# A change to a kernel

A Trainium2 kernel in raw Bass. Each change is traced through the code before it is run; then its result is given, and at the end why.

## The inputs

The reference program's inputs, by name, type and shape:

~~~text
x: float32 [2, 32, 512]
ctx_4096: float32 [2, 512, 512]
mask_1x1xSxS2_ff0: float32 [1, 1, 32, 512]
L0_xattn_x1_scale: float32 [1]
L0_xattn_x1_zp: float32 [1]
L0_xattn_x2_scale: float32 [1]
L0_xattn_x2_zp: float32 [1]
L0_attn_w_q: float32 [512, 512]
L0_attn_w_k: float32 [512, 512]
L0_attn_w_v: float32 [512, 512]
L0_attn_w_o: float32 [512, 512]
L0_ffn_router_w: float32 [512, 16]
L0_ffn_router_b: float32 [16]
L0_ffn_router_bias: float32 [16]
L0_ffn_ew1: float32 [16, 512, 128]
L0_ffn_eb1: float32 [16, 128]
L0_ffn_ew2: float32 [16, 512, 128]
L0_ffn_eb2: float32 [16, 128]
L0_ffn_ew3: float32 [16, 128, 512]
L0_ffn_eb3: float32 [16, 512]
L0_ffn_sw1: float32 [512, 256]
L0_ffn_sb1: float32 [256]
L0_ffn_sw2: float32 [512, 256]
L0_ffn_sb2: float32 [256]
L0_ffn_sw3: float32 [256, 512]
L0_ffn_sb3: float32 [512]
L1_xattn_Wq: float32 [4096, 512]
L1_xattn_Wk: float32 [1024, 512]
L1_xattn_Wv: float32 [1024, 512]
L1_xattn_Wo: float32 [512, 4096]
L1_xattn_q_norm_w: float32 [128]
L1_xattn_k_norm_w: float32 [128]
L1_attn_Wq: float32 [512, 512]
L1_attn_bq: float32 [512]
L1_attn_Wk: float32 [512, 512]
L1_attn_bk: float32 [512]
L1_attn_Wv: float32 [512, 512]
L1_attn_bv: float32 [512]
L1_attn_Wo: float32 [512, 512]
L1_attn_bo: float32 [512]
L1_ffn_W: float32 [512, 512]
L1_ffn_b: float32 [512]
L1_ffn_A: float32 [64, 512]
L1_ffn_B: float32 [512, 64]
L1_ffn_gate_w: float32 [4, 512]
L1_ffn_gate_b: float32 [4]
~~~

## The kernel

This version passes the check below. Parts that the changes do not touch are left out, as marked.

~~~python
from contextlib import ExitStack
import numpy as np
import concourse.bass as bass
from concourse import mybir
F32 = mybir.dt.float32
F32R = mybir.dt.float32r
BF16 = mybir.dt.bfloat16
ALU = mybir.AluOpType
ACT = mybir.ActivationFunctionType
AX_X = mybir.AxisListType.X
P = 128
B, S, D = 2, 32, 512
T = B * S
CTX = 512
KC = D // P
NH, DK = 32, 16
DV = DK + 1
HPC = P // DK
E, INTER, GROUPS = 16, 128, 4
H, KVH, HD = 32, 8, 128
GH = H // KVH
LN_EPS = 1e-5
BIG = 1e30
RANKS = (8, 16, 32, 64)
THRESH4 = 4 * float(np.float32(0.001))
MAGIC = 1.5 * 2.0 ** 23
QMID = 128.0
C_ID, C_HM, C_T16, C_T4 = 0, 128, 136, 392
C_QW, C_KW, C_RB, C_RBIAS, C_GB, C_Q = 408, 409, 410, 426, 442, 446
C_N = 450
FB_EB, FB_SB, FB_SB3, FB_N = 0, 2048, 2304, 2816
L_AG, L_BT, L_ROWS, L_QKB, L_N = 0, 272, 784, 2320, 2832
SLOT = 2048
SLOTS = 5
(I_WK, I_WQ, I_WV, I_WO, I_W1A, I_W2A, I_SH, I_W1B, I_W2B, I_W3, I_SW3, I_XQ, I_XO) = (
    0, 1, 2, 3, 4, 6, 8, 9, 11, 13, 17, 18, 26)
ITEMS = 34
FILL = [("start", 4), ("start2", 4), ("start3", 4), ("quant", 4), ("quant2", 8), ("mix", 8), ("ln1", 1), ("heads", 3), ("soft1", 6), ("pv1", 3),
        ("ln2", 9), ("ln2b", 1), ("route", 0), ("ffn1", 2), ("ffn2", 0), ("ffn3", 3), ("ffn4", 2), ("ln3", 5), ("ln3b", 1), ("q0", 5), ("rest", 51), ("last", 4)]
WARM = [("first", 14), ("norm4", 11), ("turn4", 3), ("soft2", 8), ("pv2", 1), ("lo", 3), ("move", 2), ("norm5", 11), ("turn5", 3), ("rank", 2)]
UNITS, TILES = 32, 8
KUNITS = 16
K_FIRST = TILES
FILL_TO = {}
_n = 0
for _name, _k in FILL:
    FILL_TO[_name] = (_n, _n + _k)
    _n += _k
assert _n == 4 * UNITS
SEMS = """
# ... lines 51 to 54 left out
warm_ready dve_step const_ready scal_ready
var_ready rstd_ready xn_ready xnT_psum xT_ready
xq_ready xqT_psum xqT_ready ctx_aff q2_ready mix_done x_new
hk_ready hq_ready hkT_psum hqT_psum kbd_ready qT_sb vbd_zero vbd_ready s_done s_shift e_done pt_ready o_done ot_ready
router_done lg_ready re_done gate_ready gateT_psum gateT_ready
silu_in silu_done h_ready hT_psum hT_ready
qsq_done qms_ready rq_ready qn_ready qnT_psum qTx_ready
kv_unit_done kraw_ready kms_ready kms_eps rk_ready kn_ready kT_psum kT_ready v_ready
sx_done pmax_ready pexp_done pn_ready ptx_psum ptx_ready ox_done otx_ready
lq_done lk_done lv_done lqk_sb lv_sb vg_ready vg2_ones vg2_ready qd_psum kd_psum qd_ready kd_ready ls_done ls_shift le_done
at_ready lo_done lo_ready of_psum of_ready ly_done
xa_done ge_in ge_done xm_ready xmT_psum xmT_ready f_done fin_ready
""".split()
def build(nc, x_d, cst_d, fb_d, rw_d, ctx_d, kv_d, items_d, mask_d, late_d, l1w_d, out_d):
    with ExitStack() as ctx:
        def sb(name, shape, dt=F32):
            return ctx.enter_context(nc.sbuf_tensor(name, shape, dt))
        s = {name: ctx.enter_context(nc.semaphore(name)) for name in SEMS}
        ring = sb("ring", [P, SLOTS, SLOT])
        with nc.sbuf_tensor("cts", [P, 2, B, SLOT], F32R) as cts, nc.sbuf_tensor("wsp", [P, 2, 2, SLOT], F32R) as wsp:
# ... lines 75 to 77 left out
        V = sb("V", [P, 2, TILES, 512])
        r1 = sb("r1", [P, FB_N])
        r2 = sb("r2", [P, 3072])
        x = sb("x", [T, D])
# ... lines 82 to 85 left out
        kn = sb("kn", [P, 3, 512])
        nmask = kn[:, 2, :]
        sc = sb("sc", [P, 260])
        ps = ctx.enter_context(nc.psum_tensor("ps", [P, 8, 512], F32))
# ... lines 90 to 98 left out
        PIECES = [(("c", 0), 0, 512)] + [(("w", 0), 512 * kc, 512) for kc in range(KC)]
# ... lines 100 to 102 left out
        ACT_SPLIT_AFTER = {2: (8, 9, 10, 11), 4: (12,), 13: (13,), 18: (14,)}
        DVE_SPLIT_AFTER = {6: (12,), 13: (13,), 18: (14,)}
        l1w = [lastw[:, i, :].rearrange("p (k n) -> p k n", k=KC) for i in range(5)]
        otx = lastw[:, 5, :].rearrange("p (h t) -> p h t", t=T)
        late = lastw[:, 6:8, :].rearrange("p a n -> p (a n)")[:, 0:L_N]
# ... lines 108 to 111 left out
        kbd = r2[:, 0:2048].rearrange("p (b c h k) -> p b c h k", b=B, c=KC, h=HPC)
        vbd = r2[:, 2048:3072].rearrange("p (g e) -> p g e", e=64)
        xq, xqT = r1[0:T, 0:256].bitcast(BF16), r1[:, 256:384].bitcast(BF16).rearrange("p (k t) -> p k t", k=KC)
        onesb = r1[:, 384:400].bitcast(BF16)
        mixt = r1[0:T, 512:1024]
        fb = r1
        fa, fs, fh = r2[:, 0:512], r2[:, 512:1024], r2[:, 1024:1536]
        fhT = [r2[:, 1536 + 512 * i:2048 + 512 * i].rearrange("p (j h t) -> p j h t", j=4, h=2) for i in range(2)]
        fhTs = r2[:, 2560:2688].rearrange("p (h t) -> p h t", h=2)
        fss = r2[:, 2688:2816]
        fhs = r2[:, 2816:2944]
        gateT = r2[0:E, 2944:3008]
        qTx = r1[:, 0:2048].rearrange("p (g b n) -> p g b n", b=B, n=P)
        qsq, qn = r2[:, 0:512], [r2[:, 512:1024], r2[:, 1024:1536]]
        pb = [r2[:, 512 * i:512 * i + 512] for i in range(3)]
        ptb = [r2[:, 1536 + 512 * i:2048 + 512 * i] for i in range(2)]
        qd = r1[0:DK, 0:2048].rearrange("p (t n) -> p t n", n=NH)
        kd = r2[0:DK, 0:2048].rearrange("p (t n) -> p t n", n=NH)
        lq, lk = r1[:, 2048:2304], r1[:, 2304:2560]
        heads_out = r1[:, 0:256]
        lv, vg = kn[0:T, 0, :], kn[0:T, 1, :].rearrange("p (d t) -> p d t", t=32)
        vg2 = kn[:, 2, 0:16 * DV].rearrange("p (d t) -> p d t", t=16)
        lp, at = r2[:, 2048:2560], r2[:, 2560:3072]
        of = lastw[:, 5, 0:256].rearrange("p (i t) -> p i t", i=4)
        xm, xmT = lastw[0:T, 5, 256:320], lastw[0:T, 5, 320:384]
        SBANKS = (6, 0, 1)
        QPARTS = [(n, 8 * j, 8 * j + 8) for j, n in enumerate((3, 4, 5, 6))]
        KPARTS = [(7, 0, 8), (0, 8, 16), (1, 16, 24), (2, 24, 28), (3, 28, 32)]
        ident = cst[:, C_ID:C_ID + P]
        hmask = cst[:, C_HM:C_HM + HPC]
        st6, mv = sc[0:T, 0:6], sc[0:T, 6:8]
        ve, rstd = sc[0:T, 8:9], sc[0:T, 9:10]
        nhalf = sc[:, 10:14]
        r1s, r2s, off1, off2, sss, rsum, row = (sc[:, 14:15], sc[:, 15:16], sc[:, 16:17], sc[:, 17:18], sc[:, 18:19],
                                                sc[0:T, 19:20], sc[0:T, 20:21])
        rstd2 = sc[:, 9:10]
        nw = sc[:, 22:23]
        mx, sm, rc = sc[:, 24:40], sc[:, 40:56], sc[:, 56:72]
# ... lines 150 to 160 left out
        def bank(n):
            return ps[:, n, :]
        def halves(n, lo=0, w=256):
            return [ps[T * h:T * h + T, n, lo:lo + w] for h in range(2)]
        def slot(i):
            return ring[:, i % SLOTS, :]
        def key_of(u):
            return u - K_FIRST if 0 <= u - K_FIRST < KUNITS else None
        def value_of(u):
            return None if key_of(u) is not None else u if u < K_FIRST else u - KUNITS
        def turned(n):
            return key_of(n // 4 - 3) if n % 4 == 1 else None
        def ended(n0, n1):
            return [u for u in range(UNITS) if n0 <= 4 * u + 3 < n1]
        def kms_q(m):
            return sc[:, 112 + 4 * m:116 + 4 * m]
        def copy_qk(copy, eng, first):
            for dst, parts, psum, ready in ((qd, QPARTS, "qd_psum", "qd_ready"), (kd, KPARTS, "kd_psum", "kd_ready")):
                for j in range(first, len(parts), 2):
                    n, h0, h1 = parts[j]
                    eng.wait_ge(s[psum], j + 1)
                    copy(dst[:, :, h0:h1], ps[0:DK, n, 0:T * (h1 - h0)].rearrange("p (n t) -> p t n", t=T))\
                        .then_inc(s[ready], 1)
        def wait_low(eng, i):
            eng.wait_ge(s["low_done"], i + 1)
        block = ctx.enter_context(nc.Block())
        @block.sync
        def _(sp):
            def load_item(i):
                if i >= SLOTS:
                    sp.wait_ge(s["item_used"], i - SLOTS + 1)
                if i == SLOTS - 1:
                    sp.wait_ge(s["mix_done"], 1)
                sp.dma_start(slot(i), items_d[i]).then_inc(s[f"slot{i % SLOTS}"], 16)
            def load_raw(i):
                key, lo, n = PIECES[i]
                if key == ("w", 2):
                    wait_low(sp, 11)
                if key == ("w", 3):
                    sp.wait_ge(s["q2_ready"], B)
                sp.dma_start(raw[key][:, lo:lo + n], kv_d[key[1] + 2 * (key[0] == "w")][:, lo:lo + n])\
                  .then_inc(s[f"raw_in{i}"], 16)
# ... lines 203 to 230 left out
            for i in range(5):
                sp.dma_start(lastw[:, i, :], l1w_d[i]).then_inc(s[f"l1w_in{i}"], 16)
            sp.dma_start(late, late_d).then_inc(s["late_in"], 16)
            for i in range(ITEMS - 8 + SLOTS, ITEMS):
                load_item(i)
# ... lines 236 to 240 left out
        def _(pe):
            def fill(name):
                n0, n1 = FILL_TO[name]
                for n in range(n0, n1):
# ... lines 245 to 254 left out
                    if part == 0 and kc == 0 and tile:
                        wait_low(pe, 4 + tile)
                    if kc == 0 and tile == 0 and part:
                        wait_low(pe, 11 + part)
# ... lines 259 to 265 left out
                    if ki is not None:
# ... lines 267 to 271 left out
                        mm.then_inc(s["kT_psum"], 1)
            def warm(name, n, src=None):
                src = cst[:, 0:256].bitcast(BF16) if src is None else src
                for _ in range(dict(WARM)[name]):
                    pe.matmul(bank(n), src[:, 0:P], src, start=True, stop=True)
            def item(i):
                pe.wait_ge(s[f"slot{i % SLOTS}"], 16 * (i // SLOTS + 1))
            def turn_xn(n):
                pe.wait_ge(s["xn_ready"], n)
                for kc in range(KC):
                    mm = pe.transpose(ps[:, 5, T * kc:T * kc + T], xn[:, P * kc:P * kc + P], ident[0:T, 0:T])
                mm.then_inc(s["xnT_psum"], 1)
            def project(n, lhs, w, start=True, stop=True):
                for kc in range(KC):
                    for h in range(2):
                        mm = pe.matmul(halves(n)[h], lhs[:, kc, :], w[:, kc, 256 * h:256 * h + 256],
                                       start=(start and kc == 0), stop=(stop and kc == KC - 1), skip_group_check=True)
                return mm
# ... lines 290 to 315 left out
            for i, n in ((I_WK, 7), (I_WQ, 3)):
                item(i)
                project(n, xT, slot(i).rearrange("p (k n) -> p k n", k=KC)).then_inc(s["item_used"], 1)
            def turn_heads(src, ready, n, done):
                pe.wait_ge(s[ready], 1)
                for j in range(2):
                    mm = pe.transpose(ps[:, n, P * j:P * j + P], src[:, P * j:P * j + P], ident)
                mm.then_inc(s[done], 1)
            turn_heads(hk, "hk_ready", 4, "hkT_psum")
            item(I_WV)
# ... lines 326 to 366 left out
            def expert_in(i, n):
                for a in range(2):
                    item(i + a)
                    w = slot(i + a).rearrange("p (k h n) -> p k h n", k=2, h=2)
                    for k in range(2):
                        for h in range(2):
                            mm = pe.matmul(ps[T * h:T * h + T, n, :], xT[:, 2 * a + k, :], w[:, k, h, :],
                                           start=(a == 0 and k == 0), stop=(a == 1 and k == 1))
                    mm.then_inc(s["item_used"], 1)
# ... lines 376 to 389 left out
            fill("ffn2")
            def turn_h(src, n, w):
                pe.wait_ge(s["h_ready"], n)
                if n == 1:
                    pe.wait_ge(s["xT_ready"], 2)
                else:
                    pe.wait_ge(s["hT_ready"], n - 1)
                for j in range(w):
                    mm = pe.transpose(ps[:, 5, P * j:P * j + P], src[:, P * j:P * j + P], ident)
                mm.then_inc(s["hT_psum"], 1)
# ... lines 400 to 421 left out
            pe.wait_ge(s["gate_ready"], 1)
            pe.transpose(ps[0:E, 7, 256:256 + T], gate[0:T, :], ident[0:T, 0:T]).then_inc(s["gateT_psum"], 1)
            w3 = slot(I_SW3)
            for e in range(2):
# ... lines 426 to 437 left out
            def turn_q(m):
                pe.wait_ge(s["qn_ready"], m + 1)
                if m >= 1:
                    pe.wait_ge(s["qTx_ready"], 2 * m)
                for j in range(4):
                    mm = pe.transpose(ps[:, 5, P * j:P * j + P], qn[m % 2][:, P * j:P * j + P], ident)
                mm.then_inc(s["qnT_psum"], 1)
# ... lines 445 to 459 left out
            NU = KVH * B
            pe.wait_ge(s["kT_ready"], KUNITS)
            pe.wait_ge(s["qTx_ready"], 8)
            def out_heads(g):
                i = I_XO + g
                item(i)
                pe.wait_ge(s["otx_ready"], 2 * g + 2)
                w = slot(i).rearrange("p (j n) -> p j n", j=GH)
                for j in range(GH):
                    for h in range(2):
                        mm = pe.matmul(halves(7)[h], otx[:, GH * g + j, :], w[:, j, 256 * h:256 * h + 256],
                                       start=(g == 0 and j == 0), stop=(g == KVH - 1 and j == GH - 1),
                                       skip_group_check=True)
                mm.then_inc(s["item_used"], 1)
            for k in range(NU + 3):
# ... lines 475 to 493 left out
                if 0 <= u < NU:
# ... lines 495 to 500 left out
                                       ptb[u % 2][:, P * j:P * j + P], start=(j == 0), stop=(j == 3))
                    mm.then_inc(s["ox_done"], 1)
                if u >= 3 and u % 2 == 1:
                    out_heads(u // 2 - 1)
            out_heads(KVH - 1)
            warm("norm4", 6)
            turn_xn(4)
            warm("turn4", 6)
            pe.wait_ge(s["xT_ready"], 4)
            for n, i, done in ((0, 0, "lq_done"), (2, 2, "lv_done"), (1, 1, "lk_done")):
                pe.wait_ge(s[f"l1w_in{i}"], 16)
                project(n, xT, l1w[i]).then_inc(s[done], 1)
            for w, (src, parts, done) in enumerate(((lq, QPARTS, "qd_psum"), (lk, KPARTS, "kd_psum"))):
                pe.wait_ge(s["lqk_sb"], w + 1)
                if w == 1:
                    pe.wait_ge(s["lv_sb"], 1)
                for n, h0, h1 in parts:
                    if w == 1 and n == QPARTS[0][0]:
                        pe.wait_ge(s["qd_ready"], 4)
                    for j, hh in enumerate(range(h0 // 2, h1 // 2)):
                        mm = pe.transpose(ps[0:DK, n, P * j:P * j + P], src[:, DK * hh:DK * hh + DK], ident)
                    mm.then_inc(s[done], 1)
            pe.wait_ge(s["qd_ready"], 4)
            pe.wait_ge(s["kd_ready"], 5)
            for f in range(2):
                for tt in range(8):
                    for c in range(4):
                        t = 16 * c + 8 * f + tt
                        mm = pe.matmul(ps[S * c:S * c + S, 4 + f, NH * tt:NH * tt + NH], qd[:, t, :], kd[:, t, :],
                                       start=True, stop=True)
                mm.then_inc(s["ls_done"], 1)
            warm("soft2", 2)
            pe.wait_ge(s["vg2_ones"], 1)
            pe.wait_ge(s["vg2_ready"], 4)
            for f in range(2):
                pe.wait_ge(s["at_ready"], f + 1)
                for tt in range(8):
                    for c in range(4):
                        t = 8 * f + tt
                        mm = pe.matmul(ps[S * c:S * c + S, 6 + f, DV * tt:DV * tt + DV],
                                       at[NH * c:NH * c + NH, NH * t:NH * t + NH], vg2[NH * c:NH * c + NH, :, t],
                                       start=True, stop=True)
                mm.then_inc(s["lo_done"], 1)
                warm(("pv2", "lo")[f], 2)
            pe.wait_ge(s["lo_ready"], 2)
            for j in range(4):
                for c in range(4):
                    src = heads_out[S * c:S * c + S, :].rearrange("p (t i j) -> p j i t", i=4, j=4)[:, j]
                    dst = ps[S * j:S * j + S, c, 0:64].rearrange("p (i t) -> p i t", i=4)
                    mm = pe.matmul(dst, ident[S * c:S * c + S, S * c:S * c + S], src, start=True, stop=True)
            mm.then_inc(s["of_psum"], 1)
            pe.wait_ge(s["l1w_in3"], 16)
            warm("move", 5)
            pe.wait_ge(s["of_ready"], 1)
            project(4, of, l1w[3]).then_inc(s["ly_done"], 1)
            warm("norm5", 0)
            turn_xn(5)
            warm("turn5", 0)
            pe.wait_ge(s["xT_ready"], 5)
            for kc in range(KC):
# ... lines 561 to 566 left out
            pe.wait_ge(s["xm_ready"], 1)
            pe.transpose(ps[0:T, 2, 0:T], xm, ident[0:T, 0:T]).then_inc(s["xmT_psum"], 1)
            pe.wait_ge(s["xmT_ready"], 1)
            for h in range(2):
# ... lines 571 to 573 left out
        def _(dve):
            steps = [0]
            def link(ins):
                steps[0] += 1
                ins.then_inc(s["dve_step"], 1)
                dve.wait_ge(s["dve_step"], steps[0])
            def evac(name):
                for u in ended(*FILL_TO[name]):
                    v = key_of(u - 1)
                    if v is not None:
                        dve.wait_ge(s["rk_ready"], v + 1)
                        for g in range(4):
                            cols = kn[:, v % 3, HD * g:HD * g + HD]
                            ins = dve.tensor_scalar(cols, cols, rk[v % 2][:, g:g + 1], None, ALU.mult)
                        ins.then_inc(s["kn_ready"], 1)
                    for i in DVE_SPLIT_AFTER.get(u, ()):
                        split(i)
            def split(i):
                key, lo, n = PIECES[i]
                dve.wait_ge(s["high_done"], i + 1)
                hi, low = hi_lo[key]
                dve.tensor_tensor(low[:, lo:lo + n], raw[key][:, lo:lo + n], hi[:, lo:lo + n].bitcast(F32),
                                  ALU.subtract).then_inc(s["low_done"], 1)
            def normalise(n):
                link(dve.bn_stats(st6, x[:, :]))
                link(dve.bn_aggr(mv, st6))
                dve.tensor_scalar(ve, mv[:, 1:2], LN_EPS, None, ALU.add).then_inc(s["var_ready"], 1)
                dve.wait_ge(s["rstd_ready"], n + 1)
                ins = dve.tensor_scalar(xn[:, :], x[:, :], mv[:, 0:1], rstd, ALU.subtract, ALU.mult)
                if n:
                    ins.then_inc(s["xn_ready"], 1)
                else:
                    link(ins)
            def centre(n):
                link(dve.bn_stats(st6, x[:, :]))
                link(dve.bn_aggr(mv, st6))
                dve.tensor_scalar(ve, mv[:, 1:2], LN_EPS, None, ALU.add).then_inc(s["var_ready"], 1)
                dve.tensor_scalar(xn[:, :], x[:, :], mv[:, 0:1], None, ALU.subtract).then_inc(s["xn_ready"], 1)
                dve.wait_ge(s["rstd_ready"], n + 1)
                link(dve.tensor_copy(rstd2[T:P, :], rstd))
            def add_halves(n):
                a = dve.tensor_tensor(x[:, 0:256], halves(n)[0], x[:, 0:256], ALU.add)
                link(a)
                link(dve.tensor_tensor(x[:, 256:512], halves(n)[1], x[:, 256:512], ALU.add))
            dve.memset(kn[:, 0, 0:256], 1.0).then_inc(s["warm_ready"], 1)
            dve.memset(nhalf, -0.5).then_inc(s["const_ready"], 1)
            dve.memset(onesb, 1.0).then_inc(s["const_ready"], 1)
# ... lines 621 to 623 left out
            q = cst[:, C_Q:C_Q + 4]
            dve.tensor_copy(r1[0:T, 400:432].bitcast(BF16), ident[0:T, 0:T]).then_inc(s["const_ready"], 1)
            dve.reciprocal(r1s, q[:, 0:1])
            dve.reciprocal(r2s, q[:, 2:3]).then_inc(s["scal_ready"], 1)
# ... lines 628 to 659 left out
            for b in range(B):
                kTp = ps[:, 4, 0:256].rearrange("p (j h b k) -> p h j b k", j=2, h=2, b=B)[:, :, :, b, :]
                for c in range(KC):
                    ins = dve.tensor_tensor(kbd[:, b, c, :, :], kTp[:, c // 2, c % 2, :].unsqueeze(1).to_broadcast([P, HPC, S]),
                                            hmask.unsqueeze(2).to_broadcast([P, HPC, S]), ALU.mult)
                ins.then_inc(s["kbd_ready"], 1)
            evac("heads")
            s3 = bank(7).rearrange("p (g k) -> p g k", k=S)
# ... lines 668 to 670 left out
            link(dve.tensor_reduce(mx, s3, AX_X, ALU.max))
            dve.tensor_tensor(s3, s3, mx.unsqueeze(2).to_broadcast(wide), ALU.subtract).then_inc(s["s_shift"], 1)
            dve.wait_ge(s["e_done"], 1)
            link(dve.tensor_reduce(sm, e3, AX_X, ALU.add))
# ... lines 675 to 693 left out
            def top2(vals, n, tri, keep):
                a, b2 = pairs[:, 0:n, 0:n], pairs2[:, 0:n, 0:n]
                other, own = vals.unsqueeze(1).to_broadcast([P, n, n]), vals.unsqueeze(2).to_broadcast([P, n, n])
                dve.tensor_tensor(a, other, own, ALU.is_gt)
                link(dve.tensor_tensor(b2, other, own, ALU.is_equal))
                link(dve.tensor_tensor(b2, b2, tri, ALU.mult))
                link(dve.tensor_tensor(a, a, b2, ALU.add))
                link(dve.tensor_reduce(keep, a, AX_X, ALU.add))
                link(dve.tensor_scalar(keep, keep, 1.5, None, ALU.is_lt))
# ... lines 703 to 715 left out
            def inner(r):
                eb = fb[:, 1024 * r:1024 * r + 1024]
                dve.wait_ge(s["item_used"], (I_W1A, I_W1B)[r] + 2)
                dve.tensor_tensor(fa, bank(3), eb[:, 0:512], ALU.add).then_inc(s["silu_in"], 1)
            def gated(r):
                eb = fb[:, 1024 * r:1024 * r + 1024]
                dve.wait_ge(s["item_used"], (I_W2A, I_W2B)[r] + 2)
                link(dve.tensor_tensor(bank(4), bank(4), eb[:, 512:1024], ALU.add))
                dve.wait_ge(s["silu_done"], (1, 3)[r])
                if r == 1:
                    dve.wait_ge(s["hT_psum"], 1)
                for j in range(4):
                    ins = dve.scalar_tensor_tensor(fh[:, P * j:P * j + P], fs[:, P * j:P * j + P],
                                                   gsel[:, 4 * r + j:4 * r + j + 1], bank(4)[:, P * j:P * j + P],
                                                   ALU.mult, ALU.mult)
                ins.then_inc(s["h_ready"], 1)
            dve.wait_ge(s["fb_in"], 16)
            evac("route")
# ... lines 734 to 753 left out
            for m in range(4):
# ... lines 755 to 760 left out
                dve.tensor_tensor(qn[m % 2].rearrange("p (g d) -> p g d", d=HD),
                                  bank((3, 4, 6, 7)[m]).rearrange("p (g d) -> p g d", d=HD),
                                  kms_q(m).unsqueeze(2).to_broadcast([P, 4, HD]), ALU.mult).then_inc(s["qn_ready"], 1)
            evac("q0")
            evac("rest")
# ... lines 766 to 768 left out
            NU = KVH * B
            def out_copy(u):
                g, b = u // B, u % B
                dve.wait_ge(s["ox_done"], u + 1)
                dve.tensor_copy(otx[:, GH * g:GH * g + GH, S * b:S * b + S],
                                ps[:, 3 + u % 2, 0:P].rearrange("p (h t) -> p h t", h=GH)).then_inc(s["otx_ready"], 1)
            for u in range(NU + 2):
# ... lines 776 to 781 left out
                if u == 0:
                    evac("last")
                if u >= 1 and u <= NU:
                    v = u - 1
                    dve.wait_ge(s["pexp_done"], v + 1)
                    link(dve.reciprocal(prc[:, v:v + 1], psm[:, v:v + 1]))
                    dve.tensor_scalar(pb[v % 3], pb[v % 3], prc[:, v:v + 1], None, ALU.mult).then_inc(s["pn_ready"], 1)
                if u >= 4:
                    out_copy(u - 4)
            for u in range(NU - 2, NU):
                out_copy(u)
            dve.wait_ge(s["item_used"], ITEMS)
            add_halves(7)
            centre(4)
            dve.wait_ge(s["late_in"], 16)
            qkb = late[:, L_QKB:L_QKB + 512]
            rows = late[0:T, L_ROWS:L_ROWS + 1536]
            dve.wait_ge(s["lq_done"], 1)
            dve.scalar_tensor_tensor(lq, ps[:, 0, 0:256], rstd2, qkb[:, 0:256], ALU.mult, ALU.add)\
               .then_inc(s["lqk_sb"], 1)
            dve.wait_ge(s["lv_done"], 1)
            for h in range(2):
                ins = dve.scalar_tensor_tensor(lv[:, 256 * h:256 * h + 256], halves(2)[h], rstd2[T * h:T * h + T, :],
                                               rows[:, 256 * h:256 * h + 256], ALU.mult, ALU.add)
            ins.then_inc(s["lv_sb"], 1)
            dve.wait_ge(s["lv_sb"], 1)
            dve.transpose(kn[0:T, 1, :], lv).then_inc(s["vg_ready"], 1)
            dve.wait_ge(s["lk_done"], 1)
            dve.scalar_tensor_tensor(lk, ps[:, 1, 0:256], rstd2, qkb[:, 256:512], ALU.mult, ALU.add)\
               .then_inc(s["lqk_sb"], 1)
            copy_qk(dve.tensor_copy, dve, 1)
            half = [P, 8, S]
            for f in range(2):
                cols = slice(256 * f, 256 * f + 256)
                lp3 = lp[:, cols].rearrange("p (g k) -> p g k", k=S)
                dve.wait_ge(s["ls_done"], f + 1)
                s3 = bank(4 + f)[:, 0:256].rearrange("p (g k) -> p g k", k=S)
                m = mx[:, 8 * f:8 * f + 8]
                link(dve.tensor_reduce(m, s3, AX_X, ALU.max))
                dve.tensor_tensor(lp3, s3, m.unsqueeze(2).to_broadcast(half), ALU.subtract).then_inc(s["ls_shift"], 1)
            for f in range(2):
                cols = slice(256 * f, 256 * f + 256)
                dve.wait_ge(s["le_done"], f + 1)
                link(dve.scalar_tensor_tensor(lp[:, cols], bank(4 + f)[:, 0:256], THRESH4, lp[:, cols],
                                              ALU.is_gt, ALU.mult))
                dve.transpose(at[:, cols], lp[:, cols]).then_inc(s["at_ready"], 1)
            for f in range(2):
                dve.wait_ge(s["lo_done"], f + 1)
                o3 = bank(6 + f)[:, 0:8 * DV].rearrange("p (t d) -> p t d", d=DV)
                link(dve.reciprocal(rc[:, 8 * f:8 * f + 8].unsqueeze(2), o3[:, :, DK:DV]))
                dve.tensor_tensor(heads_out[:, P * f:P * f + P].rearrange("p (t d) -> p t d", d=DK), o3[:, :, 0:DK],
                                  rc[:, 8 * f:8 * f + 8].unsqueeze(2).to_broadcast([P, 8, DK]), ALU.mult)\
                   .then_inc(s["lo_ready"], 1)
            link(dve.tensor_tensor(x[:, :], x[:, :], rows[:, 512:1024], ALU.add))
            dve.wait_ge(s["ly_done"], 1)
            add_halves(4)
            centre(5)
            before = sc[0:T, 72:80]
            dve.memset(before[:, 0:1], 0.0)
            link(dve.tensor_tensor(x[:, :], x[:, :], rows[:, 1024:1536], ALU.add))
            dve.wait_ge(s["xa_done"], 1)
            link(dve.scalar_tensor_tensor(gsc, ps[0:T, 4, 64:68], rstd, cst[0:T, C_GB:C_GB + 4], ALU.mult, ALU.add))
            dve.tensor_reduce(rz[0:T, 0:1], gsc, AX_X, ALU.max, negate=True).then_inc(s["ge_in"], 1)
            dve.wait_ge(s["ge_done"], 1)
            top, inv, f = rz[0:T, 1:2], rz[0:T, 2:3], lg[0:T, 0:8]
            dve.tensor_copy(before[:, 1:2], ge[:, 0:1])
            dve.tensor_tensor(before[:, 2:4], ge[:, 0:1].to_broadcast([T, 2]), ge[:, 1:2].to_broadcast([T, 2]), ALU.max)
            link(dve.tensor_reduce(top, ge, AX_X, ALU.max))
            dve.tensor_tensor(before[:, 4:8], before[:, 2:3].to_broadcast([T, 4]), ge[:, 2:3].to_broadcast([T, 4]), ALU.max)
            link(dve.reciprocal(inv, top))
            link(dve.scalar_tensor_tensor(f, before, top, top.to_broadcast([T, 8]), ALU.is_lt, ALU.mult))
            dve.scalar_tensor_tensor(xm.rearrange("p (i j) -> p i j", j=8),
                                     ps[0:T, 4, 0:64].rearrange("p (i j) -> p i j", j=8), inv,
                                     f.unsqueeze(2).to_broadcast([T, 8, 8]), ALU.mult, ALU.mult)\
               .then_inc(s["xm_ready"], 1)
            dve.wait_ge(s["xmT_psum"], 1)
# ... lines 858 to 864 left out
        def _(act):
            def evac(name):
                n0, n1 = FILL_TO[name]
                for n in range(n0, n1):
                    u = n // 4
                    ki = turned(n)
                    if ki is not None:
                        act.wait_ge(s["kT_psum"], ki + 1)
                        g, b, c = 4 * (ki // TILES), ki % TILES // 4, ki % 4
                        act.activation(kT[:, g:g + 4, b, P * c:P * c + P],
                                       bank(2).rearrange("p (g n) -> p g n", g=4), ACT.Copy).then_inc(s["kT_ready"], 1)
                    if n % 4 != 3:
                        continue
                    act.wait_ge(s["kv_unit_done"], u + 1)
                    k = key_of(u)
                    if k is not None:
                        if k >= 3:
                            act.wait_ge(s["kT_psum"], k - 2)
                        act.activation(kn[:, k % 3, :], bank(u % 2), ACT.Copy).then_inc(s["kraw_ready"], 1)
                        act.wait_ge(s["kraw_ready"], k + 1)
                        if k >= 2:
# ... lines 886 to 888 left out
                        for g in range(4):
                            head = slice(HD * g, HD * g + HD)
                            ins = act.activation(ksq[:, head], kn[:, k % 3, head], ACT.Square,
                                                 scale=float(HD ** -0.5), accum_out=kms[k % 2][:, g:g + 1])
                        ins.then_inc(s["kms_ready"], 1)
                    else:
                        v = value_of(u)
# ... lines 896 to 899 left out
            def split(i):
                key, lo, n = PIECES[i]
                act.wait_ge(s[f"raw_in{i}"], 16)
                if key[0] == "w" and key[1] >= 2:
                    act.wait_ge(s["kv_unit_done"], TILES * (key[1] - 1))
                act.activation(hi_lo[key][0][:, lo:lo + n], raw[key][:, lo:lo + n], ACT.Copy)\
                   .then_inc(s["high_done"], 1)
            def copy_xT(n):
                act.wait_ge(s["xnT_psum"], n)
                act.activation(xT[:, :, :], ps[:, 5, 0:256].rearrange("p (k t) -> p k t", k=KC), ACT.Copy)\
                   .then_inc(s["xT_ready"], 1)
# ... lines 911 to 914 left out
            def affine(b):
                act.wait_ge(s[f"ctx_in{b}"], 16)
                act.activation(ctxn[:, 4 * b:4 * b + 4, :], ctxn[:, 4 * b:4 * b + 4, :], ACT.Identity,
                               bias=cst[:, C_Q + 3:C_Q + 4], scale=r2s).then_inc(s["ctx_aff"], 1)
            evac("start")
            evac("start2")
# ... lines 921 to 932 left out
            act.wait_ge(s["item_used"], I_WQ + 1)
            act.activation(hq, ps[:, 3, 0:256], ACT.Copy).then_inc(s["hq_ready"], 1)
            act.wait_ge(s["hqT_psum"], 1)
            act.activation(qTs.rearrange("p (h j) t -> p h j t", h=2),
                           ps[:, 5, 0:256].rearrange("p (j h t) -> p h j t", j=2, h=2), ACT.Copy).then_inc(s["qT_sb"], 1)
            act.wait_ge(s["item_used"], I_WV + 1)
            act.wait_ge(s["vbd_zero"], 1)
# ... lines 940 to 944 left out
            act.wait_ge(s["s_shift"], 1)
            act.activation(bank(3), bank(7), ACT.Exp, scale=0.25).then_inc(s["e_done"], 1)
            evac("soft1")
            act.wait_ge(s["o_done"], 1)
            act.activation(ots, ps[:, 4, 0:256].rearrange("p (c t) -> p c t", c=KC), ACT.Copy).then_inc(s["ot_ready"], 1)
            evac("pv1")
            evac("ln2")
# ... lines 952 to 954 left out
            act.activation(re, lg, ACT.Exp, bias=rz[:, 0:1], accum_out=rz[:, 1:2]).then_inc(s["re_done"], 1)
            def copy_hT(n, dst, w):
                act.wait_ge(s["hT_psum"], n)
                act.activation(dst, ps[:, 5, 0:w], ACT.Copy).then_inc(s["hT_ready"], 1)
            evac("route")
            act.wait_ge(s["silu_in"], 1)
# ... lines 961 to 973 left out
            act.wait_ge(s["gateT_psum"], 1)
            act.activation(gateT, ps[0:E, 7, 256:256 + T], ACT.Copy).then_inc(s["gateT_ready"], 1)
            evac("ln3")
            copy_xT(3)
            evac("ln3b")
            def copy_qT(m):
                act.wait_ge(s["qnT_psum"], m + 1)
                for a in range(2):
                    act.activation(qTx[:, 4 * a + m].rearrange("p b (j t) -> p b j t", j=GH),
                                   bank(5).rearrange("p (j a b t) -> p a b j t", j=GH, a=2, b=B)[:, a], ACT.Copy,
                                   scale=nw).then_inc(s["qTx_ready"], 1)
            for m in range(4):
                act.wait_ge(s["item_used"], I_XQ + 2 * m + 2)
# ... lines 987 to 995 left out
            NU = KVH * B
            for u in range(NU + 2):
                if u < NU:
                    act.wait_ge(s["pmax_ready"], u + 1)
                    act.activation(pb[u % 3], pb[u % 3], ACT.Exp, bias=pmx[:, u:u + 1], scale=-1.0,
                                   accum_out=psm[:, u:u + 1]).then_inc(s["pexp_done"], 1)
                if u == 0:
                    evac("last")
                if u >= 2:
                    v = u - 2
                    act.wait_ge(s["ptx_psum"], v + 1)
                    if v >= 2:
                        act.wait_ge(s["ox_done"], v - 1)
                    act.activation(ptb[v % 2], bank((2, 5)[v % 2]), ACT.Copy).then_inc(s["ptx_ready"], 1)
            copy_xT(4)
            copy_qk(lambda out, src: act.activation(out, src, ACT.Copy), act, 0)
            for f in range(2):
                act.wait_ge(s["ls_shift"], f + 1)
                act.activation(lp[:, 256 * f:256 * f + 256], lp[:, 256 * f:256 * f + 256], ACT.Exp, scale=0.25)\
                   .then_inc(s["le_done"], 1)
            act.wait_ge(s["of_psum"], 1)
            act.activation(of.rearrange("p i (c t) -> p i c t", c=4),
                           ps[:, 0:4, 0:64].rearrange("p c (i t) -> p i c t", i=4), ACT.Copy)\
               .then_inc(s["of_ready"], 1)
            copy_xT(5)
# ... lines 1021 to 1023 left out
        def _(pool):
            def evac(name):
                for u in ended(*FILL_TO[name]):
                    k = key_of(u)
                    if k is not None:
                        pool.wait_ge(s["kms_ready"], k + 1)
                        pool.tensor_scalar(kms[k % 2], kms[k % 2], LN_EPS, None, ALU.add).then_inc(s["kms_eps"], 1)
                        pool.wait_ge(s["kms_eps"], k + 1)
                        if k >= 2:
                            pool.wait_ge(s["kn_ready"], k - 1)
                        pool.tensor_tensor(rk[k % 2], kms[k % 2], nhalf, ALU.pow).then_inc(s["rk_ready"], 1)
            def rsqrt_var(n):
                pool.wait_ge(s["var_ready"], n + 1)
                pool.tensor_tensor(rstd, ve, nhalf[0:T, 0:1], ALU.pow).then_inc(s["rstd_ready"], 1)
            pool.memset(vbd, 0.0).then_inc(s["vbd_zero"], 1)
            pool.wait_ge(s["const_ready"], 1)
            rsqrt_var(0)
            rsqrt_var(1)
# ... lines 1042 to 1049 left out
            for m in range(4):
                pool.wait_ge(s["qms_ready"], m + 1)
                pool.tensor_tensor(kms_q(m), kms_q(m), nhalf, ALU.pow).then_inc(s["rq_ready"], 1)
            evac("q0")
            evac("rest")
            evac("last")
            rsqrt_var(4)
            pool.memset(vg2[:, DK, :], 1.0).then_inc(s["vg2_ones"], 1)
            pool.wait_ge(s["vg2_ones"], 1)
            pool.wait_ge(s["vg_ready"], 1)
            for c in range(4):
                tb, th = c // 2, c % 2
                pool.tensor_copy(vg2[S * c:S * c + S, 0:DK, :], vg[S * tb:S * tb + S, :, 16 * th:16 * th + 16])\
                    .then_inc(s["vg2_ready"], 1)
            rsqrt_var(5)
def kernel(**inputs):
    import concourse.bacc as _bacc
    from concourse.bass_utils import run_bass_kernel_spmd as _run
    i = {k: np.asarray(v) for k, v in inputs.items()}
    f32 = np.float32
    def chunks(w, n=P):
        return w.reshape(-1, n, w.shape[1]).transpose(1, 0, 2)
    def rep(v, n=P):
        return np.broadcast_to(v.reshape(1, -1), (n, v.size))
    x_d = i["x"].reshape(T, D)
    ctx = i["ctx_4096"]
    ctx_d = ctx.reshape(B, KC, P, D).transpose(2, 0, 1, 3).reshape(P, B * KC, D)
    tri = lambda n: rep(np.tril(np.ones((n, n), f32), -1))
    cst_d = np.concatenate([
        np.eye(P, dtype=f32), np.kron(np.eye(HPC, dtype=f32), np.ones((DK, 1), f32)), tri(16), tri(4),
# ... lines 1080 to 1082 left out
    ], axis=1)
    wkT, wvT = i["L1_xattn_Wk"].T, i["L1_xattn_Wv"].T
    tiles = [chunks(c.T).reshape(P, KC, 4, P).transpose(0, 2, 1, 3).reshape(P, SLOT) for c in ctx]
    parts = (wvT[:, :512], wkT[:, :512], wkT[:, 512:], wvT[:, 512:])
# ... lines 1087 to 1102 left out
    items += list(i["L1_xattn_Wo"].T.reshape(KVH, GH, HD, D).transpose(0, 2, 1, 3).reshape(KVH, P, SLOT))
    items_d = np.stack(items)
    eb = np.stack([i[f"L0_ffn_eb{n}"].reshape(2, 2, 512) for n in (1, 2)])
    sbs = np.stack([i[f"L0_ffn_sb{n}"].reshape(2, INTER) for n in (1, 2)])
    fb_d = np.concatenate([
        np.repeat(eb.transpose(2, 1, 0, 3).reshape(2, 2048), T, axis=0),
        np.repeat(sbs.transpose(1, 0, 2).reshape(2, 256), T, axis=0), rep(i["L0_ffn_sb3"])], axis=1)
    rw_d = chunks(i["L0_ffn_router_w"]).reshape(P, 64)
    mask_d = i["mask_1x1xSxS2_ff0"].reshape(S, CTX)
    by_d = lambda w: w.reshape(2, 16, DK, -1).transpose(2, 1, 0, 3).reshape(D, -1)
    lwo = i["L1_attn_Wo"].T.reshape(2, 16, 4, 4, D).transpose(3, 1, 0, 2, 4).reshape(P, SLOT)
    l1w_d = np.stack([chunks(i["L1_attn_Wq"].T).reshape(P, SLOT), chunks(i["L1_attn_Wk"].T).reshape(P, SLOT),
                      chunks(by_d(i["L1_attn_Wv"]).T).reshape(P, SLOT), lwo, chunks(i["L1_ffn_W"].T).reshape(P, SLOT)])
    ag = chunks(np.concatenate([i["L1_ffn_A"].T, i["L1_ffn_gate_w"].T], axis=1)).reshape(P, 272)
    bt = np.concatenate([i["L1_ffn_B"].T, np.zeros((P - 64, D), f32)])
    qkb = np.concatenate([np.repeat(i[f"L1_attn_b{n}"].reshape(2, 256), T, axis=0) for n in "qk"], axis=1)
    late_d = np.concatenate([ag, bt, rep(by_d(i["L1_attn_bv"])), rep(i["L1_attn_bo"]), rep(i["L1_ffn_b"]), qkb], axis=1)
    nc = _bacc.Bacc("TRN2", target_bir_lowering=False, num_devices=1)
    arrays, args = {}, []
    for name, a in (("x", x_d), ("cst", cst_d), ("fb", fb_d), ("rw", rw_d), ("ctx", ctx_d), ("kv", kv_d),
                    ("items", items_d), ("mask", mask_d), ("late", late_d), ("l1w", l1w_d)):
        a = np.ascontiguousarray(a)
        arrays[f"in_{name}"] = a
        args.append(nc.dram_tensor(f"in_{name}", a.shape, mybir.dt.from_np(a.dtype), kind="ExternalInput").ap())
    out = nc.dram_tensor("out_latents", (T, D), F32, kind="ExternalOutput").ap()
    build(nc, *args, out)
    r = _run(nc, [arrays], core_ids=[0])
    return r.results[0]["out_latents"].reshape(B, S, D)
~~~

## The check

Each version is built for the chip and then run in the instruction-level simulator with its race detector on. The run must end, and the outputs must be finite and agree with the reference within bounds. A version can fail by a data race, a semaphore race, a deadlock, NaN or inf, wrong values, a read of memory that it has not written, or a refusal by the build. The simulator fills memory that was never written with NaN and refuses most reads of bytes that still belong to an earlier tile. The race detector takes semaphore waits and drains, with what follows from them, as order. Queue order serves between TensorE's matmuls and transposes, except in the row-tile case below; on another engine it does not order a compute instruction's write after an earlier compute instruction's read, whatever the distance. It also counts as data races, when nothing orders them, two engines on one PSUM bank and 32-partition quadrant, reads included; two matmuls from different row tiles of one tiling mode into one bank and quadrant; and two Pool instructions in which different Q7 cores both read or both write the same 16 partitions, the cores being counted from each operand's start partition. A wait on an engine's compute instruction covers its earlier compute instructions. Most reads of SBUF or PSUM bytes last written under another tensor's name are refused, padding included.

## Change 1, to the kernel above

~~~diff
--- before.py
+++ after.py
@@ -29,7 +29,7 @@
 C_QW, C_KW, C_RB, C_RBIAS, C_GB, C_Q = 408, 409, 410, 426, 442, 446
 C_N = 450
 FB_EB, FB_SB, FB_SB3, FB_N = 0, 2048, 2304, 2816
-L_AG, L_BT, L_ROWS, L_QKB, L_N = 0, 272, 784, 2320, 2832
+L_AG, L_BT, L_BV, L_ROWS, L_QKB, L_N = 0, 272, 784, 800, 1824, 2336
 SLOT = 2048
 SLOTS = 5
 (I_WK, I_WQ, I_WV, I_WO, I_W1A, I_W2A, I_SH, I_W1B, I_W2B, I_W3, I_SW3, I_XQ, I_XO) = (
@@ -37,7 +37,7 @@
 ITEMS = 34
 FILL = [("start", 4), ("start2", 4), ("start3", 4), ("quant", 4), ("quant2", 8), ("mix", 8), ("ln1", 1), ("heads", 3), ("soft1", 6), ("pv1", 3),
         ("ln2", 9), ("ln2b", 1), ("route", 0), ("ffn1", 2), ("ffn2", 0), ("ffn3", 3), ("ffn4", 2), ("ln3", 5), ("ln3b", 1), ("q0", 5), ("rest", 51), ("last", 4)]
-WARM = [("first", 14), ("norm4", 11), ("turn4", 3), ("soft2", 8), ("pv2", 1), ("lo", 3), ("move", 2), ("norm5", 11), ("turn5", 3), ("rank", 2)]
+WARM = [("first", 14), ("norm4", 11), ("turn4", 3), ("soft2", 10), ("pv2", 1), ("lo", 3), ("move", 2), ("norm5", 11), ("turn5", 3), ("rank", 2)]
 UNITS, TILES = 32, 8
 KUNITS = 16
 K_FIRST = TILES
@@ -61,7 +61,7 @@
 qsq_done qms_ready rq_ready qn_ready qnT_psum qTx_ready
 kv_unit_done kraw_ready kms_ready kms_eps rk_ready kn_ready kT_psum kT_ready v_ready
 sx_done pmax_ready pexp_done pn_ready ptx_psum ptx_ready ox_done otx_ready
-lq_done lk_done lv_done lqk_sb lv_sb vg_ready vg2_ones vg2_ready qd_psum kd_psum qd_ready kd_ready ls_done ls_shift le_done
+lq_done lk_done lv_done lqk_turned lv_sb vg_ready vg2_ones vg2_ready qd_ready kd_ready ls_done ls_shift le_done
 at_ready lo_done lo_ready of_psum of_ready ly_done
 xa_done ge_in ge_done xm_ready xmT_psum xmT_ready f_done fin_ready
 """.split()
@@ -125,9 +125,9 @@
         qsq, qn = r2[:, 0:512], [r2[:, 512:1024], r2[:, 1024:1536]]
         pb = [r2[:, 512 * i:512 * i + 512] for i in range(3)]
         ptb = [r2[:, 1536 + 512 * i:2048 + 512 * i] for i in range(2)]
-        qd = r1[0:DK, 0:2048].rearrange("p (t n) -> p t n", n=NH)
-        kd = r2[0:DK, 0:2048].rearrange("p (t n) -> p t n", n=NH)
-        lq, lk = r1[:, 2048:2304], r1[:, 2304:2560]
+        qd = r1[:, 0:1024].rearrange("p (t n) -> p t n", n=NH)
+        kd = r2[:, 0:1024].rearrange("p (t n) -> p t n", n=NH)
+        lq, lk = (r1[:, 1024 + 512 * i:1536 + 512 * i].rearrange("p (n e) -> p n e", e=32) for i in range(2))
         heads_out = r1[:, 0:256]
         lv, vg = kn[0:T, 0, :], kn[0:T, 1, :].rearrange("p (d t) -> p d t", t=32)
         vg2 = kn[:, 2, 0:16 * DV].rearrange("p (d t) -> p d t", t=16)
@@ -135,8 +135,6 @@
         of = lastw[:, 5, 0:256].rearrange("p (i t) -> p i t", i=4)
         xm, xmT = lastw[0:T, 5, 256:320], lastw[0:T, 5, 320:384]
         SBANKS = (6, 0, 1)
-        QPARTS = [(n, 8 * j, 8 * j + 8) for j, n in enumerate((3, 4, 5, 6))]
-        KPARTS = [(7, 0, 8), (0, 8, 16), (1, 16, 24), (2, 24, 28), (3, 28, 32)]
         ident = cst[:, C_ID:C_ID + P]
         hmask = cst[:, C_HM:C_HM + HPC]
         st6, mv = sc[0:T, 0:6], sc[0:T, 6:8]
@@ -174,13 +172,8 @@
             return [u for u in range(UNITS) if n0 <= 4 * u + 3 < n1]
         def kms_q(m):
             return sc[:, 112 + 4 * m:116 + 4 * m]
-        def copy_qk(copy, eng, first):
-            for dst, parts, psum, ready in ((qd, QPARTS, "qd_psum", "qd_ready"), (kd, KPARTS, "kd_psum", "kd_ready")):
-                for j in range(first, len(parts), 2):
-                    n, h0, h1 = parts[j]
-                    eng.wait_ge(s[psum], j + 1)
-                    copy(dst[:, :, h0:h1], ps[0:DK, n, 0:T * (h1 - h0)].rearrange("p (n t) -> p t n", t=T))\
-                        .then_inc(s[ready], 1)
+        def side(x3, h, t0=0, t1=S):
+            return x3[T * h:T * h + T, t0:t1].rearrange("p t (n i) -> p t n i", i=2)
         def wait_low(eng, i):
             eng.wait_ge(s["low_done"], i + 1)
         block = ctx.enter_context(nc.Block())
@@ -507,29 +500,19 @@
             turn_xn(4)
             warm("turn4", 6)
             pe.wait_ge(s["xT_ready"], 4)
-            for n, i, done in ((0, 0, "lq_done"), (2, 2, "lv_done"), (1, 1, "lk_done")):
+            for n, i, done in ((0, 0, "lq_done"), (1, 1, "lk_done"), (2, 2, "lv_done")):
                 pe.wait_ge(s[f"l1w_in{i}"], 16)
                 project(n, xT, l1w[i]).then_inc(s[done], 1)
-            for w, (src, parts, done) in enumerate(((lq, QPARTS, "qd_psum"), (lk, KPARTS, "kd_psum"))):
-                pe.wait_ge(s["lqk_sb"], w + 1)
-                if w == 1:
-                    pe.wait_ge(s["lv_sb"], 1)
-                for n, h0, h1 in parts:
-                    if w == 1 and n == QPARTS[0][0]:
-                        pe.wait_ge(s["qd_ready"], 4)
-                    for j, hh in enumerate(range(h0 // 2, h1 // 2)):
-                        mm = pe.transpose(ps[0:DK, n, P * j:P * j + P], src[:, DK * hh:DK * hh + DK], ident)
-                    mm.then_inc(s[done], 1)
-            pe.wait_ge(s["qd_ready"], 4)
-            pe.wait_ge(s["kd_ready"], 5)
+            pe.wait_ge(s["qd_ready"], 1)
+            pe.wait_ge(s["kd_ready"], 2)
             for f in range(2):
                 for tt in range(8):
                     for c in range(4):
-                        t = 16 * c + 8 * f + tt
-                        mm = pe.matmul(ps[S * c:S * c + S, 4 + f, NH * tt:NH * tt + NH], qd[:, t, :], kd[:, t, :],
+                        rows, t = slice(S * (c // 2), S * (c // 2) + DK), 16 * (c % 2) + 8 * f + tt
+                        mm = pe.matmul(ps[S * c:S * c + S, 4 + f, NH * tt:NH * tt + NH], qd[rows, t, :], kd[rows, t, :],
                                        start=True, stop=True)
                 mm.then_inc(s["ls_done"], 1)
-            warm("soft2", 2)
+            warm("soft2", 3)
             pe.wait_ge(s["vg2_ones"], 1)
             pe.wait_ge(s["vg2_ready"], 4)
             for f in range(2):
@@ -541,7 +524,7 @@
                                        at[NH * c:NH * c + NH, NH * t:NH * t + NH], vg2[NH * c:NH * c + NH, :, t],
                                        start=True, stop=True)
                 mm.then_inc(s["lo_done"], 1)
-                warm(("pv2", "lo")[f], 2)
+                warm(("pv2", "lo")[f], 3)
             pe.wait_ge(s["lo_ready"], 2)
             for j in range(4):
                 for c in range(4):
@@ -795,21 +778,15 @@
             centre(4)
             dve.wait_ge(s["late_in"], 16)
             qkb = late[:, L_QKB:L_QKB + 512]
-            rows = late[0:T, L_ROWS:L_ROWS + 1536]
-            dve.wait_ge(s["lq_done"], 1)
-            dve.scalar_tensor_tensor(lq, ps[:, 0, 0:256], rstd2, qkb[:, 0:256], ALU.mult, ALU.add)\
-               .then_inc(s["lqk_sb"], 1)
-            dve.wait_ge(s["lv_done"], 1)
-            for h in range(2):
-                ins = dve.scalar_tensor_tensor(lv[:, 256 * h:256 * h + 256], halves(2)[h], rstd2[T * h:T * h + T, :],
-                                               rows[:, 256 * h:256 * h + 256], ALU.mult, ALU.add)
-            ins.then_inc(s["lv_sb"], 1)
-            dve.wait_ge(s["lv_sb"], 1)
-            dve.transpose(kn[0:T, 1, :], lv).then_inc(s["vg_ready"], 1)
-            dve.wait_ge(s["lk_done"], 1)
-            dve.scalar_tensor_tensor(lk, ps[:, 1, 0:256], rstd2, qkb[:, 256:512], ALU.mult, ALU.add)\
-               .then_inc(s["lqk_sb"], 1)
-            copy_qk(dve.tensor_copy, dve, 1)
+            rows = late[0:T, L_ROWS:L_ROWS + 1024]
+            for n, (done, src, dst) in enumerate((("lq_done", lq, qd), ("lk_done", lk, kd))):
+                dve.wait_ge(s[done], 1)
+                link(dve.scalar_tensor_tensor(src[:, :, 0:DK], ps[:, n, 0:256].rearrange("p (n d) -> p n d", d=DK), rstd2,
+                                              qkb[:, 256 * n:256 * n + 256].rearrange("p (n d) -> p n d", d=DK),
+                                              ALU.mult, ALU.add))
+                dve.transpose(dst.rearrange("p t (n i) -> p i n t", i=2)[:, 0], src).then_inc(s["lqk_turned"], 1)
+            dve.wait_ge(s["lqk_turned"], 2)
+            dve.tensor_copy(side(kd, 0, 16)[:, :, :, 1], side(kd, 1, 16)[:, :, :, 0]).then_inc(s["kd_ready"], 1)
             half = [P, 8, S]
             for f in range(2):
                 cols = slice(256 * f, 256 * f + 256)
@@ -819,6 +796,9 @@
                 m = mx[:, 8 * f:8 * f + 8]
                 link(dve.tensor_reduce(m, s3, AX_X, ALU.max))
                 dve.tensor_tensor(lp3, s3, m.unsqueeze(2).to_broadcast(half), ALU.subtract).then_inc(s["ls_shift"], 1)
+                if f == 0:
+                    dve.wait_ge(s["lv_sb"], 2)
+                    dve.transpose(kn[0:T, 1, :], lv).then_inc(s["vg_ready"], 1)
             for f in range(2):
                 cols = slice(256 * f, 256 * f + 256)
                 dve.wait_ge(s["le_done"], f + 1)
@@ -832,13 +812,13 @@
                 dve.tensor_tensor(heads_out[:, P * f:P * f + P].rearrange("p (t d) -> p t d", d=DK), o3[:, :, 0:DK],
                                   rc[:, 8 * f:8 * f + 8].unsqueeze(2).to_broadcast([P, 8, DK]), ALU.mult)\
                    .then_inc(s["lo_ready"], 1)
-            link(dve.tensor_tensor(x[:, :], x[:, :], rows[:, 512:1024], ALU.add))
+            link(dve.tensor_tensor(x[:, :], x[:, :], rows[:, 0:512], ALU.add))
             dve.wait_ge(s["ly_done"], 1)
             add_halves(4)
             centre(5)
             before = sc[0:T, 72:80]
             dve.memset(before[:, 0:1], 0.0)
-            link(dve.tensor_tensor(x[:, :], x[:, :], rows[:, 1024:1536], ALU.add))
+            link(dve.tensor_tensor(x[:, :], x[:, :], rows[:, 512:1024], ALU.add))
             dve.wait_ge(s["xa_done"], 1)
             link(dve.scalar_tensor_tensor(gsc, ps[0:T, 4, 64:68], rstd, cst[0:T, C_GB:C_GB + 4], ALU.mult, ALU.add))
             dve.tensor_reduce(rz[0:T, 0:1], gsc, AX_X, ALU.max, negate=True).then_inc(s["ge_in"], 1)
@@ -1008,7 +988,14 @@
                         act.wait_ge(s["ox_done"], v - 1)
                     act.activation(ptb[v % 2], bank((2, 5)[v % 2]), ACT.Copy).then_inc(s["ptx_ready"], 1)
             copy_xT(4)
-            copy_qk(lambda out, src: act.activation(out, src, ACT.Copy), act, 0)
+            act.wait_ge(s["lqk_turned"], 1)
+            act.activation(side(qd, 0)[:, :, :, 1], side(qd, 1)[:, :, :, 0], ACT.Copy).then_inc(s["qd_ready"], 1)
+            act.wait_ge(s["lqk_turned"], 2)
+            act.activation(side(kd, 0, 0, 16)[:, :, :, 1], side(kd, 1, 0, 16)[:, :, :, 0], ACT.Copy).then_inc(s["kd_ready"], 1)
+            act.wait_ge(s["lv_done"], 1)
+            for h in range(2):
+                act.activation(lv[:, 256 * h:256 * h + 256], halves(2)[h], ACT.Copy, scale=rstd2[T * h:T * h + T, :])\
+                   .then_inc(s["lv_sb"], 1)
             for f in range(2):
                 act.wait_ge(s["ls_shift"], f + 1)
                 act.activation(lp[:, 256 * f:256 * f + 256], lp[:, 256 * f:256 * f + 256], ACT.Exp, scale=0.25)\
@@ -1059,7 +1046,8 @@
             pool.wait_ge(s["vg_ready"], 1)
             for c in range(4):
                 tb, th = c // 2, c % 2
-                pool.tensor_copy(vg2[S * c:S * c + S, 0:DK, :], vg[S * tb:S * tb + S, :, 16 * th:16 * th + 16])\
+                pool.tensor_tensor(vg2[S * c:S * c + S, 0:DK, :], vg[S * tb:S * tb + S, :, 16 * th:16 * th + 16],
+                                   late[S * tb:S * tb + S, L_BV:L_BV + DK].unsqueeze(2).to_broadcast([S, DK, 16]), ALU.add)\
                     .then_inc(s["vg2_ready"], 1)
             rsqrt_var(5)
 def kernel(**inputs):
@@ -1116,7 +1104,8 @@
     ag = chunks(np.concatenate([i["L1_ffn_A"].T, i["L1_ffn_gate_w"].T], axis=1)).reshape(P, 272)
     bt = np.concatenate([i["L1_ffn_B"].T, np.zeros((P - 64, D), f32)])
     qkb = np.concatenate([np.repeat(i[f"L1_attn_b{n}"].reshape(2, 256), T, axis=0) for n in "qk"], axis=1)
-    late_d = np.concatenate([ag, bt, rep(by_d(i["L1_attn_bv"])), rep(i["L1_attn_bo"]), rep(i["L1_ffn_b"]), qkb], axis=1)
+    bv = np.tile(by_d(i["L1_attn_bv"]).reshape(DK, NH).T, (P // NH, 1))
+    late_d = np.concatenate([ag, bt, bv, rep(i["L1_attn_bo"]), rep(i["L1_ffn_b"]), qkb], axis=1)
     nc = _bacc.Bacc("TRN2", target_bir_lowering=False, num_devices=1)
     arrays, args = {}, []
     for name, a in (("x", x_d), ("cst", cst_d), ("fb", fb_d), ("rw", rw_d), ("ctx", ctx_d), ("kv", kv_d),
~~~

### Trace

1. Hunks in order.
- Constants: L_BV = 784, L_ROWS = 800, L_QKB = 1824, L_N = 2336.
- WARM: soft2 becomes 10.
- Semaphores: lqk_sb, qd_psum, kd_psum go; lqk_turned comes.
- Views: qd = r1[:, 0:1024], kd = r2[:, 0:1024], lq/lk = r1[:, 1024:1536] and [:, 1536:2048] as [P,16,32].
- QPARTS, KPARTS and copy_qk go; `side` comes.
- PE: projection order is q, k, v; the transposes go; scores read 16 rows at partition 0 or 32; warms move from bank 2 to bank 3.
- DVE: q and k get affine, then DVE transpose; half of kd is copied; the vg transpose moves after the first ls_shift.
- ACT: copies all of qd and half of kd, then evacuates lv with a scale.
- Pool: the vg2 copy becomes an add with the bias in late.
- Host: bv table replaces the 512-wide row.

2. Offsets. The concatenation widths are 272, 512, 16, 512, 512, 512, with starts 0, 272, 784, 800, 1312, 1824 and total 2336. These equal the constants. `rows[:, 0:512]` is bo and `rows[:, 512:1024]` is the ffn bias, as used.

3. Head and token order. Partition p = 64h + 32b + s holds heads 16h..16h+15. The transpose of block n puts src[64h+32b+t, n, e] at partition 64h+32b+e, position (n, t). The destination view `"p t (n i) -> p i n t"` at i=0 places it at [t, 2n]. `side(qd, 0)[..., 1]` then takes half 1, so column 2n+i is head 16i+n. In the old code pair hh gave 2·hh + h, the same order, and by_d gives V that order too.

4. Scores. Old t = 16c+8f+tt over 64 tokens. New, c=0: rows 0:16, t=8f+tt. c=1: rows 0:16, t=16+8f+tt. c=2: rows 32:48, t=8f+tt, which is batch 1. c=3, f=1, tt=7: rows 32:48, t=31, old token 63. All match.

5. Do these matmuls put different row tiles into one bank and quadrant? Row tile 0 writes quadrants 0 and 1 (c=0,1); row tile 1 writes 2 and 3. `ps[S * c:S * c + S, 4 + f, ...]` keeps them disjoint, and the zero region is per quadrant. ls_done sits on the last matmul; the Trainium skill, on TensorE, says matmuls complete in program order, concurrent tiles included, so it covers both row tiles.

6. Unwritten bytes. The affine writes only `src[:, :, 0:DK]`, while the transpose reads all 32 columns. The bytes r1[:, 1024:2048] belonged to qTx, which ACT filled completely (8 writes over g, all b and n), under tensor r1. They are written and finite. They land in rows 16..31 of each block; the copies carry them, the matmul rows 0:16 and 32:48 skip them.

7. Are qd columns complete for rows below 48? i=0 comes from the transpose. i=1 comes from ACT for all t in qd; in kd, t 0..15 come from ACT and 16..31 from DVE. PE waits qd_ready 1 and kd_ready 2, the full counts. lqk_turned has increments from DVE alone: the first is q, the second k. ACT waits 1 then 2, and DVE itself waits 2 before its kd copy. Each affine has `link` before its transpose.

8. Old users of those bytes. qTx and pb were read by PE in the attention loop; DVE waits `item_used` ITEMS before touching them, and ACT follows through lqk_turned. heads_out overlaps qd; DVE writes it after lo_done, past both the PE score reads and the ACT copy. While ACT copies qd in r1[:, 0:1024], DVE writes lk at 1536:2048. The two kd copies have disjoint t ranges.

9. lv on ACT. Bank 2 is read after lv_done. `scale=rstd2[T * h:...]`: rows 0:64 are from Pool, rows 64:128 from the DVE copy linked in centre(4). ACT has waited lqk_turned, which is later on DVE, so both are ordered. The scale starts at the input's partition, and Copy with a tensor scale already appears in copy_qT. The output spans columns 0:256 and 256:512 of kn slot 0, complete; PE's readers of that slot are long past. lv_sb reaches 2 and DVE waits 2.

10. Could DVE's wait inside f=0 close a cycle? ACT does lv before its ls_shift wait and needs only lv_done and lqk_turned 2. PE issues lv without waiting on DVE beyond xT_ready 4. DVE then releases vg_ready, Pool gives vg2_ready, and PE, already past the scores, continues. No cycle.

11. Rsqrt reuse. Pool overwrites rstd in rsqrt_var(5) only after var_ready 6 from DVE, which follows the lv_sb wait. ACT's read is ordered before it.

12. Pool add. late is read after vg_ready, and DVE passed late_in before that. Both inputs start at 32·tb, in SBUF, shape [32,16,16]; output starts at 32·c. c=0 and c=1 both read partitions 0:32 from start 0, so the same cores read them; outputs are distinct. c=3: input 32:64, t 16:32, output 96:128. The vg2_ones wait orders the earlier memset. The host table has bv[n, d] in row n of every 32-row block, equal to vg's partition 32b+n and index d. Adding bias after the rstd scale gives the old value.

13. Bank traffic. Bank 3's last reader is out_copy; warm on 3 comes after qd_ready, which follows that on DVE. No one reads bank 3 again until of. The move of 2 to 3 is needed because ACT reads bank 2, and it does so without PE writing there: PE next writes bank 2 after lo_ready, which follows vg2_ready. Bank 5 scores follow xT_ready 4, covering ACT's read. Bank 4's DVE reader is covered by qd_ready. DVE's reads of banks 0 and 1 see no PE write until of.

14. Operand legality. The DVE transposes take [P,16,32] on both sides, the output with steps 2 and 32. The innermost 32 is one block, so a streamed 32x32 transpose has a well-defined target; the Trainium skill does not say whether a stepped output is refused. Copies from partition 64 to 0 start on quadrants; DVE did the like in centre. The affine has one PSUM input. Uses of the removed semaphores in omitted lines cannot be seen.

15. Weighing. No printed line shows a race, missing writer or wrong index. The riskiest new access is the transpose reading columns 16..31 of lq and lk, closed by qTx having filled those bytes and by the score rows stopping at 16. Residual risk lies in the builder's treatment of the stepped transpose output. The forecast is that the version passes.

Verdict before the run: it passes the check (chance of passing: 83 in 100).

### Result

The version passed the check.

## Why change 1 passed

A near version failed with a data race:

~~~text
PsumBankConflict: PSUM bank conflict (core 0): PE WRITE(ps) and the earlier Activation READ(ps) both use PSUM bank 2, partitions 0-31, and nothing orders them: the earlier instruction is Activation instruction #199 and engine PE is only synchronized with Activation instructions through #198.
Prior Instruction I-2552 : ACT Activation wait:S[lv_done]>=1 out=[dt.float32@kn_set:[[1536, 64], [1, 256]]] in=[dt.float32@ps_set+1024:[[4096, 64], [1, 256]], 0, dt.float32@sc_set+9:[[260, 64], [1, 1]], 0] func=ActivationFunctionType.Copy  update:S[lv_sb]++1
[cut]
~~~

From that version to this one:

~~~diff
--- before.py
+++ after.py
@@ -513,5 +513,5 @@
                                        start=True, stop=True)
                 mm.then_inc(s["ls_done"], 1)
-            warm("soft2", 2)
+            warm("soft2", 3)
             pe.wait_ge(s["vg2_ones"], 1)
             pe.wait_ge(s["vg2_ready"], 4)
@@ -525,5 +525,5 @@
                                        start=True, stop=True)
                 mm.then_inc(s["lo_done"], 1)
-                warm(("pv2", "lo")[f], 2)
+                warm(("pv2", "lo")[f], 3)
             pe.wait_ge(s["lo_ready"], 2)
             for j in range(4):
~~~

The easiest break is PSUM bank 2. The change moves the evacuation of `lv` from DVE to ACT: `act.activation(lv[...], halves(2)[h], ACT.Copy, scale=...)`, which follows ACT's own `kd` copy. PE passes the scores on `qd_ready` >= 1 and `kd_ready` >= 2. These cover ACT only through that `kd` copy, likely the message's #198. The first `lv` read is #199, with `wait:S[lv_done]>=1` and an update of `lv_sb`.

In the near version `warm("soft2", 2)` then wrote bank 2 with nothing ordering it after #199. The message does not print the PE instruction, so this warm-up is the likely one. `warm("soft2", 3)` removes the overlap. Bank 3's earlier reader, `out_copy`, precedes `lqk_turned` on DVE, and so `qd_ready`.

The deciding rule is the check's, and the PSUM page states it too: two engines on one bank and quadrant, reads included, need an order.

The other two warm-ups come after `vg2_ready` >= 4, which follows `vg_ready` and `lv_sb` >= 2, so by the code they were ordered on bank 2 too (not run alone). The kernel before the change used bank 2 safely because PE waited for `lv_sb` and for `kd_ready` >= 5.

The trace in hindsight. Step 13 decided it: it says the move is needed "because ACT reads bank 2" and clears bank 3. It is incomplete, since it does not separate the warm-ups: only `soft2` lacked an order after the `lv` reads, while `pv2` and `lo` already sat behind `vg2_ready` >= 4. Recounted without a difference: the offsets 784, 800, 1824 and 2336, score token 31 against old 63, the `kd` halves 0..15 and 16..31, and the transpose output steps 2 and 32. Step 14 left open whether the builder takes the stepped transpose output; the pass settles that for build and simulator, not for a chip. Its doubt about removed semaphores in left-out lines is closed as well, since the version built.

To carry over. When a PSUM evacuation moves to another engine and loses the wait that PE had on it, check every later PE write to that bank, dummy warm-up matmuls included, against the last instruction of the new reader that PE's waits cover.
